# A change to a kernel

A Trainium2 kernel in raw Bass. Each change is traced through the code before it is run; then its result is given, and at the end why.

## The inputs

The reference program's inputs, by name, type and shape:

~~~text
x: float32 [64, 128, 256]
adj: int32 [64, 128, 128]
L0_gnn_attn_w: float32 [3, 512]
L0_gnn_attn_b: float32 [3]
L0_gnn_W1: float32 [3, 256, 1024]
L0_gnn_b1: float32 [3, 1024]
L0_gnn_W2: float32 [3, 1024, 256]
L0_gnn_b2: float32 [3, 256]
L0_gnn_g1: float32 [3, 256]
L0_gnn_beta1: float32 [3, 256]
L0_gnn_g2: float32 [3, 256]
L0_gnn_beta2: float32 [3, 256]
L1_gnn_W: float32 [256, 256]
L1_gnn_a: float32 [512, 1]
L2_gnn_weights: float32 [2, 256, 256]
L2_gnn_bias: float32 [16, 256]
L3_gnn_W: float32 [256, 256]
L3_gnn_b: float32 [256]
L3_gnn_attn: float32 [256, 256]
~~~

## The kernel

This version passes the check below. Parts that the changes do not touch are left out, as marked.

~~~python
import concourse.bass as bass
from concourse import mybir
from contextlib import ExitStack
F32, F16, BF16, I32 = mybir.dt.float32, mybir.dt.float16, mybir.dt.bfloat16, mybir.dt.int32
ALU, ACT, AX = mybir.AluOpType, mybir.ActivationFunctionType, mybir.AxisListType
B, N, D = 64, 128, 256
G = 4
NG = B // G
T = G * N
L = 3
KD = D // 128
H = 4 * D
# ... lines 13 to 29 left out
def networks(nc, xs, xin, adji2, x2_in, adj2_in, ident, half, bank, x, adj, attn_w, attn_b, w1, b1_down, w2, b2, g1, beta1, g2, beta2, g1_down, beta1_down, w1g, a1g, w2g, bias, w3, w3_out, b3, b3_down, attn3, out):
    ctx = ExitStack()
    with ctx:
# ... lines 33 to 36 left out
        mask = sb("mask", [128, NG, G, N], BF16)
# ... lines 38 to 56 left out
        v = sb("v", [128, G, N])
        pts = sb("pts", [128, G, N])
        junk = sb("junk", [128, 2, D])
        edge = sb("edge", [128, G, N])
# ... lines 61 to 67 left out
        off_diag = adji2[:, 1, 2, 0:N // 2].bitcast(BF16)
# ... lines 69 to 99 left out
        wm = room0[:, 1024:1536].rearrange("p (k o) -> p k o", k=KD)
        wb = room0[:, 1536:2048].rearrange("p (k o) -> p k o", k=KD)
        mq = room1[:, 0:512].rearrange("p (k o) -> p k o", k=KD)
        biasm = room1[:, 512:640].bitcast(BF16)
# ... lines 104 to 109 left out
        cnt = room1[:, 1728:1984].bitcast(BF16)
# ... lines 111 to 125 left out
        u2t = z[:, :, :].rearrange("p g d -> p (g d)").rearrange("p (k t) -> p k t", k=KD)
# ... lines 127 to 162 left out
        def pair(banks, g):
            return banks[g // 2][:, (g % 2) * D:(g % 2 + 1) * D]
# ... lines 165 to 235 left out
        mc = ff
# ... lines 237 to 271 left out
        u2_turned, u2t_done = sem("u2_turned"), sem("u2t_done")
        mout = sem("mout")
        u3_turned, u3t_done = sem("u3_turned"), sem("u3t_done")
        qt_ready, qt_done = sem("qt_ready"), sem("qt_done")
# ... lines 276 to 396 left out
        def _(eng):
# ... lines 398 to 456 left out
            def late_mask(n):
                eng.wait_ge(late_edge_ready, 2 * n + 2)
                eng.tensor_tensor(out=mask[:, n + NG_FIRST, :, :], in0=late_edge[:, :, :],
                                  in1=off_diag[:, :].unsqueeze(1).to_broadcast([128, G, N]), op=ALU.mult)\
# ... lines 461 to 575 left out
        def _(eng):
# ... lines 577 to 607 left out
            def bend(s):
                if there(s):
                    eng.wait_ge(si_ready, s + 1)
                    eng.wait_ge(spread_ready, s + 1)
                    for g in range(G):
                        ins = eng.activation(v[:, g, :], sp[:, g * N:(g + 1) * N], ACT.Relu, scale=1.0 - SLOPE,
# ... lines 614 to 654 left out
                    ins.then_inc(u1_ready, 1)
            def banks_out(s, banks, ready, dst, done, bias_col=None):
                if inside(s):
                    for k in range(2):
                        eng.wait_ge(ready, 2 * s + k + 1)
                        if bias_col is None:
                            eng.activation(dst(k), banks[k][:, :], ACT.Copy).then_inc(done, 1)
                        else:
                            eng.activation(dst(k), banks[k][:, :], ACT.Identity, bias=bias_col[:, k:k + 1])\
                               .then_inc(done, 1)
            def one_out(s, src, ready, dst, done):
                if inside(s):
                    eng.wait_ge(ready, s + 1)
                    eng.activation(dst, src, ACT.Copy).then_inc(done, 1)
            def outer_bend(s):
                if inside(s):
                    eng.wait_ge(fspread, s + 1)
                    eng.wait_ge(si2_ready, s + 1)
                    wait(eng, fturn, s)
                    for g in range(G):
                        ins = eng.activation(vf[:, g, :], fs(s)[:, g * N:(g + 1) * N], ACT.Relu, bias=si2[:, g:g + 1],
                                             scale=1.0 - SLOPE)
                    ins.then_inc(fbent, 1)
            def outer_exps(s, src, dst, nm, rs, scores_ready, done):
                if inside(s):
                    eng.wait_ge(scores_ready, s + 1)
                    for g in range(G):
                        ins = eng.activation(dst[:, g, :], src(g), ACT.Exp, bias=nm[:, g:g + 1],
                                             accum_out=rs[:, g:g + 1])
                    ins.then_inc(done, 1)
            def grown(s, banks, agg_ready, ri, ri_ready, e, e_ready, e_read):
                if inside(s):
                    eng.wait_ge(ri_ready, s + 1)
                    wait(eng, e_read, s)
                    for g in range(G):
                        eng.wait_ge(agg_ready, 2 * s + g // 2 + 1)
                        ins = eng.activation(e[:, g, :], pair(banks, g), ACT.Exp, scale=ri[:, g:g + 1])
                    ins.then_inc(e_ready, 1)
            def kept(s, banks, ri, pos, pos_ready, pos_read):
                if inside(s):
                    wait(eng, pos_read, s)
                    for g in range(G):
                        ins = eng.activation(pos[:, g, :], pair(banks, g), ACT.Relu, scale=ri[:, g:g + 1])
                    ins.then_inc(pos_ready, 1)
            def normed(s, n, src, dst, readers):
                if inside(s):
                    eng.wait_ge(n.shift_ready, s + 1)
                    for reader, count in readers:
                        wait(eng, reader, count)
                    for g in range(G):
                        ins = eng.activation(dst[:, g, :], src[:, g, :], ACT.Identity, scale=n.rstd[:, g:g + 1],
                                             bias=n.shift[:, g:g + 1])
                    ins.then_inc(n.done, 1)
            def label_counts(s):
                one_out(s, mc[1][:, :], cnt_ready, cnt[:, :], cnt_done)
            def front_probs(s):
                one_out(s, fs(s)[:, :], fturn, flat(ptf), fturn_done)
            def front_rows(s):
                banks_out(s, fa(s), fagg, lambda k: aggt[:, k, :], aggt_done)
            def front_labels(s):
                one_out(s, fl(s)[:, :].bitcast(BF16)[:, 0:T], lab_turned, labt, labt_done)
            def front_exps(s):
                outer_exps(s, lambda g: vf[:, g, :], vf, nmf, rsf, fscores, fexp)
            def first_front(t, m):
                if t == STEPS - 2 and m == 2:
                    outer_bend(0)
                if t == STEPS - 2 and m == 4:
                    front_exps(0)
                if t == STEPS - 1 and m == 1:
                    front_probs(0)
                if t == STEPS - 1 and m == 2:
                    front_rows(0)
                if t == STEPS - 1 and m == 4:
                    grown(0, fa(0), fout, rif, fri, ef, fexpd, fsum)
                if t == STEPS - 1 and m == 5:
                    kept(0, fa(0), rif, posf, fpos, u2_raw)
                if t == STEPS - 1 and m == 6:
                    outer_bend(1)
                if t == STEPS - 1 and m == 7:
                    front_exps(1)
# ... lines 735 to 742 stand in the diff
                front_rows(i + 1)
                front_labels(i + 1)
                grown(i - 1, bb, bagg, rib, bri, eb, bexpd, bsum)
                grown(i + 1, fa(i + 1), fout, rif, fri, ef, fexpd, fsum)
                banks_out(i, mc, u3_turned, lambda k: u3t[:, k, :], u3t_done)
                kept(i + 1, fa(i + 1), rif, posf, fpos, u2_raw)
                kept(i - 1, bb, rib, posb, bpos, y_raw)
                outer_bend(i + 2)
                banks_out(i, mc, qt_ready, lambda k: qt[:, k, :], qt_done, cq)
                normed(i - 2, n4, y[own], y[own], [])
                front_exps(i + 2)
                banks_out(i, bb, hh_ready, lambda k: half_of(hh, k), hh_done)
            def step(t, own, edges=None, piece=None, ends=False):
                l = layer(t) if there(t) else 0
                if isinstance(t, int) and t == 0:
                    eng.wait_ge(b1_ready, 1)
                if isinstance(t, int) and t == NG:
                    eng.wait_ge(b1_ready, 1 + 2 * KD)
                fronts = isinstance(t, int) and STEPS - 2 <= t < STEPS
                for m in range(KH):
                    gelu(t, l, m)
                    if m == 0 and edges is not None:
                        late_edges(edges)
                    if m == 1 and ends:
                        norm3(t - 3)
                    if m == 1 and piece is not None:
                        late_high_half(piece)
                    if m == 2:
                        bend(t + 2)
                        norm1(t + 1)
                    if m == 4:
                        heads(t + 1, 1 - own)
                        exps(t + 2)
                    if m == 6:
                        pt_copy(t + 2)
                    if fronts:
                        first_front(t, m)
            def spread_weights():
                eng.wait_ge(war_turned, 1)
                eng.activation(war.rearrange("p a k f -> p (a k f)"), agg[0][:, :], ACT.Copy).then_inc(war_done, 1)
            def first_product():
                for k in range(KD):
                    eng.wait_ge(aw3_ready, k + 1)
                    eng.activation(aw3[:, k, :], agg[k][:, 0:D], ACT.Copy).then_inc(aw3_done, 1)
            bend(0)
            first_up_halves()
            exps(0)
            pt_copy(0)
            first_down_halves()
            step(-1, 1)
            eng.wait_ge(one_ready, 1)
            for t in range(NG - NG_FIRST):
                step(t, t % 2, edges=t, piece=t - 1 if 1 <= t <= PIECES else None)
            two_by_two(eng, step, NG - NG_FIRST, LAST + 2)
            for t in range(LAST + 2, STEPS):
                if t == WAR_STEP + 1:
                    spread_weights()
                if t == AW3_STEP + 1:
                    first_product()
                if t == LABEL_STEP + 1:
                    front_labels(0)
                step(t, t % 2, ends=t >= LAST + 3)
            step(STEPS, 0, ends=True)
            outer_step(0, 0)
            step(STEPS + 1, 1, ends=True)
            outer_step(1, 1)
            step(STEPS + 2, 0, ends=True)
            for i in range(2, NG + 2):
                outer_step(i, i % 2)
        @block.tensor
        def _(eng):
            def spread(s):
                if there(s):
                    eng.wait_ge(cols_done, 2 * G * (s + 1))
                    wait(eng, pt_copied, s)
                    for g in range(G):
                        ins = eng.transpose(sp[:, g * N:(g + 1) * N],
                                            sij[:, G + g:G + g + 1].to_broadcast([128, 128]), ident[:, :])
                    ins.then_inc(spread_ready, 1)
            def turn(s):
                if there(s):
                    eng.wait_ge(exp_done, s + 1)
                    for g in range(G):
                        ins = eng.transpose(sp[:, g * N:(g + 1) * N], v[:, g, :], ident[:, :])
                    ins.then_inc(pt_ready, 1)
            def gather(s):
                if there(s):
# ... lines 830 to 832 left out
                    for g in range(G):
                        eng.matmul(pair(agg, g), pts[:, g, :], xs[:, slot_of(s), g, :], start=True, stop=True)\
# ... lines 835 to 851 left out
            def heads(s):
                if there(s):
                    eng.wait_ge(z_ready, s + 1)
                    for k in range(KD):
                        for g in range(G):
                            ins = eng.transpose(agg[k][:, g * N:(g + 1) * N], z[:, g, k * 128:(k + 1) * 128],
# ... lines 858 to 871 left out
            def down(t, l, k):
                if there(t):
                    eng.wait_ge(gl_done, KH * t + k + 1)
                    for g in range(G):
                        if k == 0 and g % 2 == 0:
                            wait(eng, ff_read, 2 * (t - 1) + g // 2 + 1)
                        for a, w in ((0, w2h), (0, w2l), (1, w2h)):
                            ins = eng.matmul(pair(ff, g), gt[:, a, k, g * N:(g + 1) * N], w[:, l, k, :],
                                             start=(k == 0 and a == 0 and w is w2h and g % 2 == 0),
                                             stop=(k == KH - 1 and a == 1), skip_group_check=True)
                        if k == KH - 1 and g % 2:
                            ins.then_inc(ff_ready, 1)
            def turn_features(s, src, src_ready, banks, turned):
                if inside(s):
                    eng.wait_ge(src_ready, s + 1)
                    for k in range(KD):
                        for g in range(G):
                            ins = eng.transpose(banks[k][:, g * N:(g + 1) * N], src[:, g, k * 128:(k + 1) * 128],
                                                ident[:, :])
                        ins.then_inc(turned, 1)
            def turn_probs(s, src, src_ready, bank_, turned, bank_free, free_count):
                if inside(s):
                    eng.wait_ge(src_ready, s + 1)
                    wait(eng, bank_free, free_count)
                    for g in range(G):
                        ins = eng.transpose(bank_[:, g * N:(g + 1) * N], src[:, g, :], ident[:, :])
                    ins.then_inc(turned, 1)
            def turn_labels(s, own):
                if inside(s):
                    eng.wait_ge(lab_ready, s + 1)
                    if s:
                        eng.wait_ge(fturn_done, s + 1)
                    for g in range(G):
                        ins = eng.transpose(fl(s)[:, :].bitcast(BF16)[:, g * N:(g + 1) * N], lab[:, own, g, :],
                                            identb[:, :])
                    ins.then_inc(lab_turned, 1)
            def spread_across(s):
                if inside(s):
                    eng.wait_ge(ec_ready, 2 * G * (s + 1))
                    eng.wait_ge(mk_ready, s + 1)
                    wait(eng, labt_done, s)
                    for g in range(G):
                        eng.transpose(fs(s)[:, g * N:(g + 1) * N], ec[:, G + g:G + g + 1].to_broadcast([128, 128]),
                                      ident[:, :])
                        ins = eng.matmul(fs(s)[:, g * N:(g + 1) * N], identb[:, :], mk[:, s & 3, g, :],
                                         start=False, stop=True, skip_group_check=True)
                    ins.then_inc(fspread, 1)
            def gather_across(s):
                if inside(s):
                    eng.wait_ge(fturn_done, s + 1)
                    for k in range(KD):
                        for g in range(G):
                            ins = eng.matmul(fa(s)[k][:, g * N:(g + 1) * N], xs[:, s, g, k * 128:(k + 1) * 128],
                                             ptf[:, g, :], start=True, stop=True)
                        ins.then_inc(fagg, 1)
            def project(s):
                if inside(s):
                    eng.wait_ge(aggt_done, 2 * s + 2)
                    for g in range(G):
                        for k in range(KD):
                            ins = eng.matmul(pair(fa(s), g), aggt[:, k, g * N:(g + 1) * N], wf[:, k, :],
                                             start=(k == 0), stop=(k == KD - 1))
                        if g % 2:
                            ins.then_inc(fout, 1)
            def gather_back(s):
                if inside(s):
                    eng.wait_ge(bturn_done, s + 1)
                    eng.wait_ge(hh_done, 2 * s + 2)
                    for g in range(G):
                        ins = eng.matmul(pair(bb, g), ptb[:, g, :], hh[:, g, :], start=True, stop=True)
                        if g % 2:
                            ins.then_inc(bagg, 1)
            def count(s):
                if inside(s):
                    if s == 0:
                        eng.wait_ge(ff_read, 2 * STEPS)
                    wait(eng, qt_done, 2 * s)
                    for q in range(4):
                        eng.wait_ge(hot_ready, 4 * s + q + 1)
                        for c in range(4):
                            ins = eng.matmul(mc[1][32 * c:32 * c + 32, :], pick[:, q, :], hot[:, 4 * q + c, :],
                                             start=(q == 0), stop=(q == 3), tile_position=(0, 32 * c))
# ... lines 954 to 973 stand in the diff
            def values(s):
                if inside(s):
                    if s == 0:
                        eng.wait_ge(fpos, 1)
                    wait(eng, bpos, s)
                    for g in range(G):
                        for k in range(KD):
                            eng.matmul(pair(bb, g), u3t[:, k, g * N:(g + 1) * N], wb[:, k, :],
                                       start=(k == 0), stop=False)
                        ins = eng.matmul(pair(bb, g), onesb[:, :], b3m[:, :], start=False, stop=True)
                        if g % 2:
                            ins.then_inc(hh_ready, 1)
            def back_scores(s):
                if inside(s):
                    if s == 0:
                        eng.wait_ge(labt_done, 2)
                    wait(eng, bturn_done, s)
                    eng.wait_ge(qt_done, 2 * s + 2)
                    for g in range(G):
                        for k in range(KD):
                            eng.matmul(bs[:, g * N:(g + 1) * N], qt[:, k, g * N:(g + 1) * N],
                                       u3t[:, k, g * N:(g + 1) * N], start=(k == 0), stop=False)
                        ins = eng.matmul(bs[:, g * N:(g + 1) * N], identb[:, :], mk[:, s & 3, g, :],
                                         start=False, stop=True)
                    ins.then_inc(bsc, 1)
            def spread_weights():
                eng.wait_ge(wa_ready, KD * 2)
                for a in range(2):
                    for k in range(KD):
                        c = KD * a + k
                        ins = eng.transpose(agg[0][:, c * 128:(c + 1) * 128],
                                            wa[:, k, a:a + 1].to_broadcast([128, 128]), ident[:, :])
                ins.then_inc(war_turned, 1)
            def first_product():
                eng.wait_ge(back_in, 16 * 5)
                for o in range(KD):
                    for k in range(KD):
                        ins = eng.matmul(agg[o][:, 0:D], wat[:, k, o * 128:(o + 1) * 128], wo[:, k, :],
                                         start=(k == 0), stop=(k == KD - 1))
                    ins.then_inc(aw3_ready, 1)
            def second_product():
                for o in range(KD):
                    for k in range(KD):
                        eng.matmul(agg[o][:, 0:D], wo[:, k, o * 128:(o + 1) * 128], aw3[:, k, :],
                                   start=(k == 0), stop=(k == KD - 1))
                    for k in range(KD):
                        ins = eng.matmul(agg[o][:, D:D + 1], aw3[:, k, o * 128:(o + 1) * 128], bc[:, k:k + 1],
                                         start=(k == 0), stop=(k == KD - 1))
                ins.then_inc(mq_ready, 1)
            def set_up(t):
                if t == LABEL_STEP:
                    eng.wait_ge(const2_ready, 3)
                    eng.wait_ge(htl_done, KD * (t + 2))
                    turn_labels(0, 0)
                if t in (WAR_STEP, AW3_STEP, MQ_STEP):
                    eng.wait_ge(htl_done, KD * (t + 2))
                    (spread_weights if t == WAR_STEP else first_product if t == AW3_STEP else second_product)()
            def set_up_read(t):
                if t == WAR_STEP + 1:
                    eng.wait_ge(war_done, 1)
                if t == AW3_STEP + 1:
                    eng.wait_ge(aw3_done, KD)
                if t == MQ_STEP + 1:
                    eng.wait_ge(mq_done, 1)
                if t == LABEL_STEP + 1:
                    eng.wait_ge(labt_done, 1)
            def first_front(t, m):
                if t == STEPS - 2 and m == 1:
                    eng.wait_ge(const2_ready, 3)
                    eng.wait_ge(pt_copied, STEPS)
                    spread_across(0)
                if t == STEPS - 1 and m == 1:
                    turn_probs(0, vf, ftop, fs(0), fturn, fchain, 1)
                if t == STEPS - 1 and m == 2:
                    eng.wait_ge(htl_done, KD * STEPS)
                    gather_across(0)
                if t == STEPS - 1 and m == 4:
                    project(0)
                if t == STEPS - 1 and m == 5:
                    eng.wait_ge(fturn_done, 1)
                    spread_across(1)
            def step(t, own):
                l = layer(t) if there(t) else 0
                before = layer(t - 1) if there(t - 1) else 0
                if isinstance(t, int) and t == 0:
                    eng.wait_ge(w_split, KD)
                for m in range(KH):
                    up(t, l, own, m)
                    if m == 0:
                        if isinstance(t, int):
                            set_up_read(t)
                        if isinstance(t, int) and 1 <= t <= 2 * KD:
                            eng.wait_ge(b1_ready, t + 1)
                        gather(t + 1)
                    if m == 2:
                        spread(t + 2)
                    if isinstance(t, int) and t == -1 and m == 2:
                        shift()
                    if m == 4:
                        heads(t + 1)
                    if m == KH - 1:
                        turn(t + 2)
                        if isinstance(t, int) and 0 <= t < 2 * KD:
                            late_shift(t)
                        if isinstance(t, int):
                            set_up(t)
                    if isinstance(t, int) and STEPS - 2 <= t < STEPS:
                        first_front(t, m)
                    if isinstance(t, int) and t == 0 and m == BEHIND:
                        eng.wait_ge(b1_ready, 1)
                        eng.wait_ge(w_split, KD + 1)
                    if m < BEHIND:
                        down(t - 1, before, KH - BEHIND + m)
# ... lines 1087 to 1096 stand in the diff
                gather_across(i + 1)
                turn_labels(i + 1, 1 - own)
                gather_back(i - 1)
                project(i + 1)
                turn_features(i, u3[own], n3.done, mc, u3_turned)
                spread_across(i + 2)
                queries(i)
                values(i)
                back_scores(i)
            eng.wait_ge(const_ready, 2)
            spread(0)
            turn(0)
            for t in range(-1, 6):
                step(t, t % 2)
            two_by_two(eng, step, 6, LAST + 2)
            for t in range(LAST + 2, STEPS + 1):
                step(t, t % 2)
            for i in range(NG + 2):
                outer_step(i, i % 2)
        @block.vector
        def _(eng):
            def up_low_halves():
                for k in range(KD):
                    eng.wait_ge(w_used, k + 1)
                    eng.scalar_tensor_tensor(out=w1l[:, 0, k, :], in0=stage[:, H * k:H * (k + 1)],
                                             scalar=g1c[:, 0, k:k + 1], in1=w1h[:, 0, k, :],
                                             op0=ALU.mult, op1=ALU.subtract).then_inc(w_split, 1)
            def down_low_halves():
                eng.wait_ge(w_used, KD + 1)
                eng.scalar_tensor_tensor(out=w2l[:, 0, :, :].rearrange("p k h -> p (k h)"),
                                         in0=stage[:, KD * H:2 * KD * H], scalar=WS,
                                         in1=w2h[:, 0, :, :].rearrange("p k h -> p (k h)"),
                                         op0=ALU.mult, op1=ALU.subtract).then_inc(w_split, 1)
            def first_mask(g):
                if g == 0:
                    eng.wait_ge(first_adj_in, 16)
                else:
                    eng.wait_ge(adj_in[g // 2], 16 if g == 1 else 32)
                if g:
                    eng.wait_ge(mask_chain, 2 * g)
                eng.scalar_tensor_tensor(out=edge[:, :, :], in0=adji[g // 2][:, g % 2, :, :], scalar=0.0,
                                         in1=ident[:, :].unsqueeze(1).to_broadcast([128, G, N]),
                                         op0=ALU.is_gt, op1=ALU.max).then_inc(mask_chain, 1)
                eng.wait_ge(mask_chain, 2 * g + 1)
                eng.tensor_scalar(mask[:, g, :, :], edge[:, :, :], 1.0, FAR, ALU.subtract, ALU.mult)\
                   .then_inc(mask_chain, 1)
            def shift(n, l, columns):
                eng.wait_ge(shift_ready, n + 1)
                eng.wait_ge(cut_in, 16 * 3)
                if n:
                    eng.wait_ge(b1_ready, n)
                eng.tensor_tensor(out=b1c[:, l, :], in0=b1c[:, l, :], in1=columns[:, 0:KH], op=ALU.add)\
                   .then_inc(b1_ready, 1)
            eng.wait_ge(const_ready, 2)
            eng.wait_ge(cols_in, 32)
            def cols(s):
                if there(s):
                    l, slot = layer(s), slot_of(s)
                    eng.wait_ge(x_ready, s + 1)
                    wait(eng, bent, s)
                    for g in range(G):
                        for a in range(2):
                            wait(eng, cols_done, 2 * G * s + 2 * g + a - 1)
                            eng.scalar_tensor_tensor(out=junk[:, a, :], in0=xs[:, slot, g, :], scalar=1.0,
                                                     in1=aw[:, l, a * D:(a + 1) * D], op0=ALU.mult, op1=ALU.mult,
                                                     accum_out=sij[:, a * G + g:a * G + g + 1]).then_inc(cols_done, 1)
                    eng.wait_ge(cols_done, 2 * G * (s + 1))
                    eng.tensor_scalar(si[:, :], sij[:, 0:G],
                                      ab[:, l:l + 1] if isinstance(l, int) else ab[:, bass.ds(l, 1)], 1.0 - SLOPE,
                                      ALU.add, ALU.mult).then_inc(si_ready, 1)
            def scores(s):
                if there(s):
                    eng.wait_ge(masked, s + 1)
                    eng.scalar_tensor_tensor(out=v[:, :, :], in0=sp[:, :].rearrange("p (g n) -> p g n", g=G),
                                             scalar=SLOPE, in1=v[:, :, :], op0=ALU.mult, op1=ALU.add)\
                       .then_inc(score_chain, 1)
                    eng.wait_ge(score_chain, s + 1)
                    eng.tensor_reduce(nm[:, :], v[:, :, :], AX.X, ALU.max, negate=True).then_inc(scores_ready, 1)
            def recip(s):
                if there(s):
# ... lines 1177 to 1190 left out
            def gathered(s):
                if there(s):
# ... lines 1193 to 1195 left out
                    for g in range(G):
                        eng.wait_ge(agg_ready, G * s + g // 2 * 2 + 2)
                        eng.scalar_tensor_tensor(out=z[:, g, :], in0=pair(agg, g), scalar=rinv[:, g:g + 1],
# ... lines 1199 to 1287 left out
            def normed(s, n, src, dst, readers=()):
                if inside(s):
                    eng.wait_ge(n.rstd_ready, s + 1)
                    for reader, count in readers:
                        wait(eng, reader, count)
# ... lines 1293 to 1348 left out
            def capped(s, e, e_ready, base, dst, sum_ready, readers=()):
                if inside(s):
                    eng.wait_ge(e_ready, s + 1)
                    for reader, count in readers:
                        wait(eng, reader, count)
# ... lines 1354 to 1364 left out
            def outer_step(i, own):
# ... lines 1366 to 1368 left out
                outer_moments(i, n3, lambda g: pair(mc, g), mout, per=2)
                outer_moments(i - 2, n4, lambda g: y[own][:, g, :], y_raw, shared=True)
                normed(i, n3, lambda g: pair(mc, g), u3[own], [(u3_turned, 2 * (i - 1))])
# ... lines 1372 to 1404 left out
            def middle():
                eng.tensor_tensor(out=flat(wm), in0=wm2[:, 0, :, :].rearrange("p k o -> p (k o)"),
# ... lines 1407 to 1410 left out
                for k in range(KD):
                    ins = eng.scalar_tensor_tensor(out=wm[:, k, k * 128:(k + 1) * 128], in0=ident[:, :], scalar=2.0,
                                                   in1=wm[:, k, k * 128:(k + 1) * 128], op0=ALU.mult, op1=ALU.add)
# ... lines 1414 to 1420 left out
            def set_up(t):
# ... lines 1422 to 1427 left out
                if t == WAR_STEP + 3:
                    parts(bias0, bias1, bias2, part0, part1, biasm, [row[:, a:a + 1] for a in range(3)], 3)
# ... lines 1430 to 1538 left out
def build(nc, x, adj, first, others, out):
    with (
        nc.sbuf_tensor("xs", [128, NG, G, D], F32) as xs,
        nc.sbuf_tensor("xin", [128, 2, G, D], F32) as xin,
        nc.sbuf_tensor("adji", [128, 2, G, N], I32) as adji,
# ... lines 1544 to 1547 left out
        bank = [ctx.enter_context(nc.psum_tensor(f"bank{i}", [128, T], F32)) for i in range(8)]
# ... lines 1549 to 1551 left out
def kernel(**inputs):
# ... lines 1553 to 1568 left out
    x = give("x", (NG, G, N, D))
    adj = give("adj", (NG, G, N, N))
# ... lines 1571 to 1578 left out
    out = nc.dram_tensor("out", (NG, G, N, D), F32, kind="ExternalOutput").ap()
    build(nc, x, adj, first, others, out)
    r = run(nc, [arrays], core_ids=[0])
    return r.results[0]["out"].reshape(B, N, D)
~~~

## The check

Each version is built for the chip and then run in the instruction-level simulator with its race detector on. The run must end, and the outputs must be finite and agree with the reference within bounds. A version can fail by a data race, a semaphore race, a deadlock, NaN or inf, wrong values, a read of memory that it has not written, or a refusal by the build. The simulator fills memory that was never written with NaN and refuses most reads of bytes that still belong to an earlier tile.

## Change 1, to the kernel above

~~~diff
--- before.py
+++ after.py
@@ -735,8 +735,8 @@
             def outer_step(i, own):
                 if i == 0:
                     eng.wait_ge(hb_ready, STEPS)
+                label_counts(i)
                 banks_out(i, bank[0:2], u2_turned, lambda k: u2t[:, k, :], u2t_done)
-                label_counts(i)
                 outer_exps(i - 1, lambda g: bs[:, g * N:(g + 1) * N], vb, nmb, rsb, bscores, bexp)
                 front_probs(i + 1)
                 one_out(i - 1, bs[:, :], bturn, flat(ptb), bturn_done)
@@ -954,20 +954,24 @@
                     ins.then_inc(cnt_ready, 1)
             def mid(s):
                 if inside(s):
-                    eng.wait_ge(u2t_done, 2 * s + 2)
                     eng.wait_ge(cnt_done, s + 1)
-                    for g in range(G):
+                    for i in range(2):
                         for k in range(KD):
-                            eng.matmul(pair(mc, g), u2t[:, k, g * N:(g + 1) * N], wm[:, k, :],
-                                       start=(k == 0), stop=False)
-                        ins = eng.matmul(pair(mc, g), cnt[:, g * N:(g + 1) * N], biasm[:, :], start=False, stop=True)
-                        if g % 2:
-                            ins.then_inc(mout, 1)
+                            if i == 0:
+                                eng.wait_ge(u2t_done, 2 * s + k + 1)
+                            for g in (2 * i, 2 * i + 1):
+                                eng.matmul(pair(mc, g), u2t[:, k, g * N:(g + 1) * N], wm[:, k, :],
+                                           start=(k == 0 and g % 2 == 0), stop=False, skip_group_check=True)
+                        for g in (2 * i, 2 * i + 1):
+                            ins = eng.matmul(pair(mc, g), cnt[:, g * N:(g + 1) * N], biasm[:, :], start=False,
+                                             stop=True, skip_group_check=True)
+                        ins.then_inc(mout, 1)
             def queries(s):
                 if inside(s):
-                    eng.wait_ge(u3t_done, 2 * s + 2)
                     for o in range(KD):
                         for k in range(KD):
+                            if o == 0:
+                                eng.wait_ge(u3t_done, 2 * s + 1 + k)
                             ins = eng.matmul(mc[o][:, :], mq[:, k, o * 128:(o + 1) * 128], u3t[:, k, :],
                                              start=(k == 0), stop=(k == KD - 1))
                         ins.then_inc(qt_ready, 1)
@@ -1087,10 +1091,10 @@
                     else:
                         down(t, l, m - BEHIND)
             def outer_step(i, own):
+                count(i)
                 turn_features(i, r2, n2.done, bank[0:2], u2_turned)
                 if i == 0:
                     eng.wait_ge(made, MADE)
-                count(i)
                 mid(i)
                 turn_probs(i + 1, vf, ftop, fs(i + 1), fturn, fchain, i + 2)
                 turn_probs(i - 1, vb, bexp, bs, bturn, bexp, i)
~~~

### Trace

1. The diff in order.
- Scalar `outer_step`: `label_counts(i)` (reads `mc[1]`, writes `cnt`, increments `cnt_done`) moves ahead of the copy of `bank[0:2]` to `u2t`.
- Tensor `mid`: it waits on `cnt_done` first, then on `u2t_done` per `k`. The loop becomes bank `i`, then `k`, then two `g`; start flags change, and `mout` is incremented once per bank.
- Tensor `queries`: one `u3t_done` wait of 2s+2 becomes 2s+1 at k=0 and 2s+2 at k=1, both under o=0.
- Tensor `outer_step`: `count(i)` moves ahead of `turn_features(i, r2, ...)` and, at i=0, ahead of `eng.wait_ge(made, MADE)`.

2. Accumulation in `mid`. `pair(mc, g)` is `mc[g // 2]`, columns (g%2)·256 to (g%2)·256+256, so g=0 and g=1 fill the 512 fp32 columns of one 2 KiB bank. Does g=1 at k=0 without start add onto the label counts or old queries?
- i=0, k=0: g=0 starts, which clears the written bits of the whole bank over all four quadrants, then writes columns 0:256.
- g=1 has start False; its bits are clear, so it overwrites 256:512.
- k=1: both halves add. The two `cnt` products then add `biasm`, also without start.
- i=1 repeats this in `mc[1]` for g=2 and g=3. There the earlier `count` left its bits set, and the start of g=2 clears them.
The Trainium skill's PSUM page states this rule: one start on the first matmul of the bank, and later groups in disjoint columns overwrite where bits are clear. TensorE writes land in issue order, so g=1 comes after the clear. The sums per column are wm k=0, wm k=1, then bias, as before.

3. Waits in `mid`. Scalar raises `u2t_done` once per k: at s=0 to 1 and 2, at s=7 to 15 and 16, at s=15 to 31 and 32. For i=0, k=0 reads `u2t[:, 0]` after 2s+1, and k=1 reads `u2t[:, 1]` after 2s+2. For i=1 there is no wait, but both values were already met on this queue. The increments come from one engine in order, so no other increment can satisfy a wait early.

4. Can `mid` write `mc[1]` while scalar still reads the counts there? `eng.wait_ge(cnt_done, s + 1)` stands before every matmul, and `one_out(s, mc[1][:, :], ...)` attaches the increment to the copy. Closed. During k=0, scalar may still be copying `bank[1]`. `mc = ff` is separate from `bank[0:2]` in this phase: the former code held counts in `mc[1]` across the feature transposes into `bank[0:2]`, which would have overwritten them if the banks were the same. There is no collision.

5. `mout`. The old code incremented at g=1 and g=3. The new increment follows the last `ins` of each i, again g=1 and g=3: 2s+1, then 2s+2. `outer_moments(..., mout, per=2)` therefore finds `mc[0]` finished at the first and `mc[1]` at the second. While vector reads `mc[0]`, tensor writes `mc[1]`, a different bank.

6. `queries`. `banks_out(i, mc, u3_turned, ...)` reads `mc[0]`, raises `u3t_done` to 2s+1, reads `mc[1]`, and raises it to 2s+2. Does the early start collide with a reader?
- o=0, k=0 writes `mc[0]` after 2s+1, when its only scalar read has completed. The operand `u3t[:, 0]` is complete as well.
- o=0, k=1 waits for 2s+2 before `u3t[:, 1]`.
- o=1 writes `mc[1]` after that.
For s=0 the values are 1 and 2; for s=15, 31 and 32. Vector's earlier reads of `mc` precede `n3.done`, on which `turn_features(i, u3...)` waited. The change is sound.

7. `count` moved up: its bank. It writes `mc[1]` in four 32-partition pieces. At s=0 it has `eng.wait_ge(ff_read, 2 * STEPS)`; at s=1 it has `wait(eng, qt_done, 2)`, at s=15 `wait(eng, qt_done, 30)`. `back_scores(i-1)` on the same queue already waited for the same value, so the last scalar read of `mc[1]` is over. Neither wait relied on the transposes of `r2`.

8. `cnt` as a write-after-read. `label_counts(i)` overwrites `cnt` that `mid(i-1)` read. It waits for `cnt_ready` i+1, attached to the last matmul of `count(i)`, which follows `mid(i-1)` on tensor. Matmuls complete in program order, so those reads are over. The overwrite of `u2t` still waits on `u2_turned`, whose transposes also follow `mid(i-1)`.

9. Cycle test. Scalar in step i waits for `cnt_ready`; tensor gives it after `hot_ready` 4i+1 to 4i+4 and `qt_done` 2i. At i=1, `qt_done` 2 was issued by scalar in `outer_step(0)`, before its step 1. Next tensor waits for `n2.done` and raises `u2_turned`; scalar copies; tensor enters `mid`. Among the printed instructions both queues changed order together and there is no cycle. The producer of `hot` is left out; a dependence of `hot(i)` on `u2_turned(i)` or `u2t_done(i)` would be needed to close one, and no printed line shows it.

10. The `made` wait at i=0. `count(0)` now reads `pick` and `hot` before it, and `cnt` in `room1[:, 1728:1984]` can be written before it. `hot` has its own wait. The writer of `pick` is left out; tensor has already waited `const2_ready` 3 at `LABEL_STEP`, but what that covers is not printed. On tensor, `wm` and `biasm`, the printed setup operands, are read only by `mid`, still behind `made`. For `cnt`, the chain through `ff_read` 2·STEPS reaches the end of vector's step work. Whether every former user of those bytes is included rests on lines left out.

11. Weighing. Shared-bank starts, split waits and buffer reuse all close. The riskiest new access is `count(0)` reading `pick` ahead of `made`; its own `hot_ready` and `ff_read` waits, with the earlier `const2_ready` wait, are the likely cover, although the increment for `pick` is unseen. The printed lines show no fault, so the forecast is a pass, with a data race at that first trip as the remaining risk.

Verdict before the run: it passes the check (chance of passing: 80 in 100).

### Result

The version passed the check. It also gave the right result on a Trainium2 chip.

## Why change 1 passed

A near version failed with a data race:

~~~text
PsumBankConflict: PSUM bank conflict (core 0): PE WRITE(bank4) and the earlier Activation READ(bank4) both use PSUM bank 4, partitions 0-31, and nothing orders them: the earlier instruction is Activation instruction #1637 and engine PE is only synchronized with Activation instructions through #1636.
Prior Instruction I-3282 : ACT Activation wait:S[u3_turned]>=2 out=[dt.float32@gt_set+512:[[4096, 128], [1, 512]]] in=[dt.float32@bank4_set:[[512, 128], [1, 512]], 0, 1, 0] func=ActivationFunctionType.Copy  update:S[u3t_done]++1
[cut]
~~~

From that version to this one:

~~~diff
--- before.py
+++ after.py
@@ -969,11 +969,11 @@
             def queries(s):
                 if inside(s):
-                    for k in range(KD):
-                        eng.wait_ge(u3t_done, 2 * s + 1 + k)
-                        for o in range(KD):
+                    for o in range(KD):
+                        for k in range(KD):
+                            if o == 0:
+                                eng.wait_ge(u3t_done, 2 * s + 1 + k)
                             ins = eng.matmul(mc[o][:, :], mq[:, k, o * 128:(o + 1) * 128], u3t[:, k, :],
                                              start=(k == 0), stop=(k == KD - 1))
-                            if k == KD - 1:
-                                ins.then_inc(qt_ready, 1)
+                        ins.then_inc(qt_ready, 1)
             def values(s):
                 if inside(s):
~~~

The place most easily broken is `queries`, where one wait of `2 * s + 2` became two. Scalar's `banks_out(i, mc, u3_turned, ...)` reads `mc[0]` and then `mc[1]`, raising `u3t_done` after each. With `o` outermost, the first trip waits for 2s+1 and writes only `mc[0]`. The second waits for 2s+2 before any write to `mc[1]`.

The near version had `k` outermost. After `u3t_done` 1 at s=0, its inner loop reached o=1 and wrote `mc[1]` under the same wait. The message fits this pair: the prior read waits for `u3_turned` 2, which is k=1, so bank4 is `mc[1]`; tensor was ordered only through the instruction before it. The removed wait of 2s+2 had protected both banks before the change.

The deciding rule, a PE write and a Scalar read of one bank and quadrant need an order, is in the message and in the Trainium skill's PSUM page.

In `mid`, all writes follow `cnt_done` s+1, so the label copy out of `mc[1]` is over. The start under `k == 0 and g % 2 == 0` clears a bank once. The same page says a later write without start overwrites where the bits are clear, so g=1 and g=3 begin afresh.

The trace in hindsight. The forecast was right. Step 6 decided it, pairing each `mc[o]` write with its `u3t_done` value; the near run confirms the danger it tested.

Step 4 is false in "the former code held counts in `mc[1]` across the feature transposes": there `count(i)` ran after `turn_features(i, r2, ...)`, and only the new order holds them across. The line `mc = ff` does not show which banks these are; the message puts `mc[1]` in bank4, outside `bank[0:2]`.

Step 9 left the producer of `hot` open, and step 10 the writers of `pick` and the former users of the `cnt` bytes; all rest on left-out lines. The pass settles them for this build: no cycle and no race was reported.

To carry over. When one wait for several bank copies is split into a wait per copy, check that each partial count covers every bank written under it as well as the operand slice read. Loop order decides which banks those are.
